# A change to a kernel

A Trainium2 kernel in raw Bass. Each change is traced through the code before it is run; then its result is given, and at the end why.

## The inputs

The reference program's inputs, by name, type and shape:

~~~text
x: float32 [100000, 32]
src: int32 [25000]
dst: int32 [25000]
edge_attr_16: float32 [25000, 16]
edge_weight: float32 [25000]
L0_gnn_kernel: float32 [16, 1024]
L0_gnn_bias: float32 [1024]
L1_gnn_W1: float32 [64, 32]
L1_gnn_b1: float32 [32]
L1_gnn_gamma1: float32 [32]
L1_gnn_beta1: float32 [32]
L1_gnn_W2: float32 [32, 32]
L1_gnn_b2: float32 [32]
L1_gnn_gamma2: float32 [32]
L1_gnn_beta2: float32 [32]
L3_gnn_beta: float32 [1]
L3_gnn_W1: float32 [32, 64]
L3_gnn_b1: float32 [64]
L3_gnn_W2: float32 [64, 32]
L3_gnn_b2: float32 [32]
~~~

## The kernel

This version passes the check below. Parts that the changes do not touch are left out, as marked.

~~~python
import concourse.bass as bass
from concourse import mybir
from contextlib import ExitStack
FP32 = mybir.dt.float32
I32 = mybir.dt.int32
F16 = mybir.dt.float16
BF16 = mybir.dt.bfloat16
ALU = mybir.AluOpType
ACT = mybir.ActivationFunctionType
AX = mybir.AxisListType
P = 128
D = 32
BOND = 16
# ... lines 14 to 19 left out
def gnn(nc, x, src, dst, attr, weight, bond_k, bond_b, w1a, b1a, g1a, be1a, w1b, b1b, g1b, be1b,
        beta3, w3a, b3a, w3b, b3b, out):
    NODES = x.shape[0]
    EDGES = src.shape[0]
    TILES = -(-EDGES // (P * 4)) * 4
    SLOTS = P * TILES
    QUADS = TILES // 4
    FULL_P = EDGES // TILES
    REST = EDGES - FULL_P * TILES
# ... lines 29 to 36 left out
    W_AT, DST_AT, X_AT = BOND, BOND + 1, BOND + 2
    ROW = X_AT + D
# ... lines 39 to 42 left out
    XROWS = 71
# ... lines 44 to 49 left out
    CHUNK = 28
    NC = TILES // CHUNK
    QUADS_C = CHUNK // 4
# ... lines 53 to 59 left out
    with ctx:
# ... lines 61 to 64 left out
        def sem(name):
            return ctx.enter_context(nc.semaphore(name))
# ... lines 67 to 69 left out
        edge_rows = dram("edge_rows", (SLOTS, ROW))
# ... lines 71 to 75 left out
        h_table = dram("h_table", (SLOTS, D))
# ... lines 77 to 81 left out
        wide_a, wide_b, wide_c = buf_ab[:, 0], buf_ab[:, 1], sb("wide_c", [P, TILES + 2, D])
        buf_a, buf_b, buf_c = (w[:, 0:TILES, :] for w in (wide_a, wide_b, wide_c))
# ... lines 84 to 86 left out
        x_live = spare[:, 0:TILES * D].rearrange("p (t d) -> p t d", d=D)
        packed = buf_ab[:, :, :, :].rearrange("p a t d -> p (a t d)")[:, 0:TILES * ROW].rearrange(
# ... lines 89 to 93 left out
        cnt, tot, run, turned_last = (early2[:, n * 896:n * 896 + w] for n, w in
                                      enumerate((LOS, LOS, LOS, 7 * P)))
# ... lines 96 to 119 left out
        src_raw = sb("src_raw", [P, TILES], I32)
# ... lines 121 to 132 left out
        live_in = live_words[:, TILES * 4:TILES * 8 + 8].rearrange("p (t k) -> p t k", k=4)
        LAST_AT, SLOT_AT, WEIGHT_AT, TAIL_AT = range(4)
# ... lines 135 to 156 left out
        mean = sb("mean", [P, TILES])
        var = sb("var", [P, TILES])
# ... lines 159 to 178 left out
        sums = sb("sums", [P, 2, D])
        bn_mean = sb("bn_mean", [P, D])
# ... lines 181 to 183 left out
        x_ring = [sb("x_ring0", [P, XROWS * D]),
                  buf_ab[:, :, :, :].rearrange("p a t d -> p (a t d)")[:, TILES * ROW:TILES * ROW + XROWS * D]]
        ps_t = [pb(f"ps_t{n}", [P, 4, P]) for n in range(2)]
        ps_u = [pb(f"ps_u{n}", [P, 2, BOND * D]) for n in range(2)]
        ps_o = [pb(f"ps_o{n}", [P, 4, P]) for n in range(2)]
        prod = x_ring[0][:, 0:2 * BOND * D].rearrange("p (t f) -> p t f", t=2)
        PART_W = CHUNK * KP // 2
        norm_parts = [wide_b.rearrange("p t d -> p (t d)")[:, n * PART_W:(n + 1) * PART_W].bitcast(BF16)
                      .rearrange("p (t n j) -> p t n j", n=PARTS, j=D) for n in range(2)]
        parts_t = [w_t[n][:, :, :].rearrange("p a b -> p (a b)").bitcast(BF16)[0:KP, :] for n in range(2)]
        ps_parts = [ps_t[n][:, 0:2, :].rearrange("p a b -> p (a b)").bitcast(BF16)[0:KP, :] for n in range(2)]
        ps_key = ps_t[0][:, 0:2, :].rearrange("p a b -> p (a b)")
        ps_small = ps_t[1][:, 0, :]
        ps_rank = ps_o[1][:, 3, 0:3]
        key_pair = (key_a, key_b)
        moves, key_turned = 0, []
        for level in range(1, ID_BITS + 1):
            moves += level < ID_BITS
            crossing = max(0, level - (SORT_C.bit_length() - 1))
            if crossing:
# ... lines 204 to 209 left out
        weight_loads = [(bn_par[:, n, :], p.partition_broadcast(P)) for n, p in enumerate((g1a, be1a, g1b, be1b))]
        weight_loads.append((beta_c[:, :], beta3.partition_broadcast(P)))
        for t in range(4):
            r = slice(32 * t, 32 * t + 32)
# ... lines 214 to 218 left out
        weight_loads += [(bias_par[:, n, :], p.partition_broadcast(P)) for n, p in enumerate((b1a, b1b))]
        for n in range(PARTS):
            r = slice(D * n, D * n + D)
            weight_loads += [(bond_in[r, :], bond_k), (bias_in[r, :], bond_b)]
        for t in range(2):
            r = slice(H2 * t, H2 * t + H2)
# ... lines 225 to 232 left out
        rows_stored = sem("rows_stored")
        weights_in = sem("weights_in")
        blocks_blank = sem("blocks_blank")
        dve_step = sem("dve_step")
        bond_step = sem("bond_step")
        to_pe = sem("to_pe")
        from_pe = sem("from_pe")
# ... lines 240 to 249 left out
        x_padded = sem("x_padded")
        padded_stored = [sem(f"padded_stored{n}") for n in range(2)]
        got_rows = sem("got_rows")
# ... lines 253 to 259 stand in the diff
        state_kept = sem("state_kept")
        zeros_made = sem("zeros_made")
        zeros_stored = sem("zeros_stored")
# ... lines 263 to 265 left out
        blanks_made = sem("blanks_made")
        blanks_stored = sem("blanks_stored")
        live_put = sem("live_put")
# ... lines 269 to 275 stand in the diff
        y_made = sem("y_made")
        y_put = sem("y_put")
        y3_back = sem("y3_back")
        centred = sem("centred")
        squared = sem("squared")
# ... lines 281 to 291 left out
        lin_used = sem("lin_used")
# ... lines 293 to 299 left out
        x_added = sem("x_added")
        x_stored = [sem(f"x_stored{n}") for n in range(2)]
        out_rows = sem("out_rows")
# ... lines 303 to 309 stand in the diff
                for q in range(QUADS + 1):
                    if q < QUADS:
                        first(q, q % 2)
                    if q:
                        second(q - 1, (q - 1) % 2)
                return
            with eng.Fori(0, LOOPS) as i:
                for j in range(LOOP + 1):
                    if j < LOOP:
                        first(i * LOOP + j, j % 2)
                    if j:
                        second(i * LOOP + j - 1, (j - 1) % 2)
            first(QUADS - 1, (QUADS - 1) % 2)
            second(QUADS - 1, (QUADS - 1) % 2)
        def no_second(q, s):
# ... lines 325 to 329 left out
            with eng.Else():
                layers(TILES)
        def quad(buf, q):
# ... lines 333 to 340 stand in the diff
        @block.sync
        def _(sp):
            def by_edge(to, of):
                full = FULL_P * TILES
                yield sp.dma_start(to[0:FULL_P, 0:TILES], of[0:full].rearrange("(p t) k -> p t k", t=TILES))
                yield sp.dma_start(to[FULL_P:P, 0:REST], of[full:EDGES].unsqueeze(0))
            sp.wait_ge(keys_blank, 1)
            for to in (src_raw, key_i):
# ... lines 349 to 370 left out
                .then_inc(last_stored, 16)
            sp.wait_ge(last_stored, 32)
            full = P * XCH * XROWS
# ... lines 374 to 381 stand in the diff
            sp.dma_start(live_table[0:SLOTS].rearrange("(p t) k -> p t k", p=P), live_in[:, 0:TILES])\
                .then_inc(blanks_stored, 16)
            sp.dma_start(live_table[SLOTS:SLOTS + 2].unsqueeze(0), live_in[0:1, 0:2]).then_inc(blanks_stored, 16)
            sp.wait_ge(zeros_made, 1)
            for table in (y2_table, y3_table):
                for n in range(4):
                    sp.dma_start(table.rearrange("(p t) d -> p (t d)", p=P)[:, n * ZEROS:(n + 1) * ZEROS],
                                 x_ring[0][:, 0:ZEROS]).then_inc(zeros_stored, 16)
            sp.wait_ge(input_ready, NC)
            sp.dma_start(by_slot(h_table), buf_a).then_inc(h_stored, 16)
            sp.wait_ge(count_known, 1)
            def layers(vw):
# ... lines 394 to 397 left out
                for to, of in ((live_in[:, 0:1], before[:, 0:1]), (live_in[:, 1:1 + vw], here),
                               (live_in[0:P - 1, vw + 1:vw + 2], after[:, 0:1]),
                               (live_in[P - 1:P, vw + 1:vw + 2], live_table[last + 1:last + 2].unsqueeze(0))):
# ... lines 401 to 403 left out
                sp.wait_ge(h_put, 16 * vw)
                sp.dma_start(buf_b, by_slot(h_table)).then_inc(h_back, 16)
                sp.wait_ge(state_made, 2)
                sp.dma_start(by_slot(x2_table), x_state).then_inc(state_stored, 16)
                sp.wait_ge(h_put, 16 * vw * 2)
                sp.dma_start(buf_a, by_slot(h_table)).then_inc(h_back, 16)
# ... lines 410 to 416 stand in the diff
                sp.dma_start(buf_a, by_slot(h_table)).then_inc(h_back, 16)
                sp.wait_ge(y3_back, 16)
            narrow_or_wide(sp, layers)
        @block.scalar
        def _(act):
# ... lines 422 to 426 left out
            def load(c):
                if c >= 2:
                    act.wait_ge(x_stored[c % 2], 16 * (c // 2))
                act.dma_start(x_ring[c % 2][:, :], x_rows(x, c)).then_inc(x_loaded[c % 2], 16)
# ... lines 431 to 440 left out
            left = x_ring[XCH % 2][0:XLEFT, 0:D]
            load(0)
            act.wait_ge(last_back, 32)
            for c in range(XCH):
                if c + 1 < XCH:
                    load(c + 1)
                pad(c, x_ring[c % 2][:, :].rearrange("p (r d) -> p r d", d=D),
                    last_sb[:, c * XROWS:(c + 1) * XROWS], x_pad[c % 2], padded_rows[c])
                act.wait_ge(x_added, c + 1)
                act.dma_start(x_rows(out, c), x_ring[c % 2][:, :]).then_inc(x_stored[c % 2], 16)
# ... lines 451 to 456 left out
            normed = [0]
            def square(part):
                act.wait_ge(centred, normed[0] + part + 1)
                of = act_parts[part]
                act.activation(of[2], of[1], ACT.Square).then_inc(squared, 1)
            def root(part):
                act.wait_ge(root_ready, normed[0] + part + 1)
                v = act_parts[part][4]
                act.activation(v, v, ACT.Sqrt, bias=eps_c[:, :], scale=1.0 / D).then_inc(rooted, 1)
            def norm(parts):
                act_parts[:] = parts
                for n in range(len(parts) + 1):
                    if n < len(parts):
                        square(n)
# ... lines 471 to 476 stand in the diff
                    act.wait_ge(centred, normed[0] + n + 1)
                    act.activation(buf_b[:, a:b], buf_c[:, a:b], ACT.Square).then_inc(squared, 1)
                act.wait_ge(root_ready, normed[0] + NC)
                act.activation(bn_scale[:, :], bn_scale[:, :], ACT.Sqrt, bias=eps_c[:, :], scale=1.0 / EDGES)\
                    .then_inc(rooted, NC)
                normed[0] += NC
            def copy_turned(stage, blocks):
                def copy(q, s):
                    act.wait_ge(turned, stage * QUADS + q + 1)
                    act.wait_ge(lin_mm, stage * QUADS + q + 1)
# ... lines 487 to 489 left out
            def hidden(q, s):
                act.wait_ge(hid_mm, q + 1)
                act.wait_ge(lin_mm, 3 * QUADS + q + 1)
# ... lines 493 to 498 left out
            act_parts[:] = NORM0
            def first_parts(n):
                a, b = CHUNKS[n]
                act.wait_ge(input_ready, n + 1)
                if n >= 2:
                    act.wait_ge(turned, QUADS_C * (n - 1))
                act.activation(norm_parts[n % 2][:, :, 0], buf_a[:, a:b], ACT.Copy).then_inc(parts_first, 1)
            def second_parts(n):
                a, b = CHUNKS[n]
                act.wait_ge(rest_made, n + 1)
                act.activation(norm_parts[n % 2][:, :, 1], buf_c[:, a:b], ACT.Copy).then_inc(parts_second, 1)
# ... lines 510 to 513 left out
            for n in range(NC + 1):
                stages = [square, root, first_parts, second_parts] if n < NC else [None] * 4
                for stage, ahead in zip(stages + [None], ((), (1, 2), (3,), (4,), (5, 6, 7))):
                    for j in ahead:
                        q = QUADS_C * (n - 1) + j
                        if 0 <= q < QUADS and (n or j == QUADS_C):
                            copy_parts(q, q % 2)
                    if stage:
                        stage(n)
            normed[0] += NC
            act.wait_ge(count_known, 1)
            def relu_chunk(n, to):
                a, b = CHUNKS[n]
                relus[0] += 1
                act.wait_ge(scaled, relus[0])
                act.activation(to[:, a:b], buf_c[:, a:b], ACT.Relu).then_inc(relu_done, 1)
            relus = [0]
            def layers(vw):
# ... lines 532 to 538 stand in the diff
                relu_chunk(0, buf_a)
                for n in range(NC):
                    if n + 1 < NC:
                        relu_chunk(n + 1, buf_a)
                    for q in range(QUADS_C * n, QUADS_C * n + QUADS_C):
                        copy(q, q % 2)
# ... lines 545 to 552 stand in the diff
                first_then_second(act, copy_turned(3, 1), hidden)
                normed[0], relus[0] = NC, 0
            narrow_or_wide(act, layers)
        @block.gpsimd
        def _(gp):
# ... lines 558 to 579 left out
            def gather(to, table, rows_at, signal):
                gp.indirect_dma_start(out=to, out_offset=None, in_=table,
                                      in_offset=bass.IndirectOffsetOnAxis(ap=rows_at, axis=0),
                                      bounds_check=table.shape[0] - 1,
                                      oob_is_err=False).then_inc(signal, 16)
            def scatter(table, rows_at, of, signal):
                gp.indirect_dma_start(out=table, in_=of, in_offset=None,
                                      out_offset=bass.IndirectOffsetOnAxis(ap=rows_at, axis=0),
                                      bounds_check=table.shape[0] - 1, oob_is_err=False).then_inc(signal, 16)
# ... lines 589 to 596 stand in the diff
            gp.wait_ge(dst_known, 1)
            for n in range(2):
                gp.wait_ge(padded_stored[n], 16 * ((XCH + 2 - n) // 2))
            for t in range(TILES):
                gather(x_dst_rows[:, t, :], nodes_x, dst_index[:, t:t + 1], got_dst[t // CHUNK])
            gp.wait_ge(blanks_stored, 32)
            gp.wait_ge(rows_listed, 1)
            for t in range(TILES):
                scatter(live_table, live_index[:, t:t + 1], live_rows[:, t, :], live_put)
            gp.wait_ge(h_stored, 16)
            gp.wait_ge(zeros_stored, 16 * 8)
            gp.wait_ge(count_known, 1)
            def layers(vw):
                gathers, puts_h, puts_y = [0], [0], [0]
                def live_word(j, at):
# ... lines 612 to 623 stand in the diff
                    gp.wait_ge(y_made, puts_y[0])
                    for j in range(vw):
                        scatter(table, live_y[:, j:j + 1], wide_b[:, j, :], y_put)
                    gp.wait_ge(y_put, 16 * vw * puts_y[0])
# ... lines 628 to 630 left out
                at_live(x_live, x1_table)
                put_h()
                gp.wait_ge(state_stored, 16 * 2)
                at_live(x_live, x2_table)
                put_h()
                gp.wait_ge(state_stored, 16 * 3)
                at_live(wide_b, y1_table)
                gp.wait_ge(y_listed, 1)
                put_y(y2_table)
                at_live(wide_b, y2_table)
                put_y(y3_table)
                at_live(wide_b, y3_table)
# ... lines 643 to 645 left out
                for t in range(TILES):
                    if t % 4 == 0:
                        gp.wait_ge(lin_used, 3 * QUADS + t // 4 + 3)
                    scatter(out, tail_index[:, t:t + 1], x_state[:, t, :], out_rows)
# ... lines 650 to 652 left out
        def _(v):
            steps = [0]
            def step(ins):
                steps[0] += 1
                ins.then_inc(dve_step, 1)
            def settle():
                v.wait_ge(dve_step, steps[0])
            def link(ins):
                step(ins)
                settle()
# ... lines 663 to 667 left out
            def over_t(a, n):
                return a.unsqueeze(1).to_broadcast([P, n, D])
            step(v.memset(key_i[:, :], NODES))
            step(v.memset(src_raw[:, :], NODES))
            settle()
# ... lines 673 to 676 left out
            step(v.memset(packed, 0.0))
            settle()
# ... lines 679 to 685 left out
            settle()
            v.sem_inc(blocks_blank, 1)
            v.sem_inc(bond_step, STEPS)
            v.sem_inc(lin_used, 2)
# ... lines 690 to 697 left out
            settle()
# ... lines 699 to 714 left out
            step(v.tensor_copy(packed[:, :, 0:BOND], attr_in))
            step(v.tensor_copy(packed[:, :, W_AT], key_prev[:, :]))
            step(v.tensor_copy(packed[:, :, DST_AT], dst_index[:, :]))
            settle()
# ... lines 719 to 799 left out
            for h in range(2):
                step(v.tensor_copy(cnt[:, h * LO_H:(h + 1) * LO_H], ps_o[h][:, :, :].rearrange(
                    "p a b -> p (a b)")[:, 0:LO_H]))
            settle()
            pe_does()
            for h in range(2):
                part = slice(h * LO_H, (h + 1) * LO_H)
                step(v.tensor_copy(tot[:, part], ps_u[1][:, h, 0:LO_H]))
            settle()
            link(v.tensor_tensor_scan(run, ones_wide, tot, -1.0, op0=ALU.mult, op1=ALU.add))
            link(v.tensor_tensor(run, run, tot, ALU.subtract))
            for h in range(2):
                part = slice(h * LO_H, (h + 1) * LO_H)
                step(v.tensor_tensor(run[:, part], run[:, part], ps_u[0][:, h, 0:LO_H], ALU.add))
            step(v.tensor_scalar(cnt, cnt, 0.0, float(NOWHERE), ALU.is_equal, ALU.mult))
            settle()
# ... lines 816 to 820 left out
            settle()
# ... lines 822 to 827 left out
            for c in range(XCH):
                v.wait_ge(x_padded, 2 * c + 2)
                ring = x_ring[c % 2][:, :].rearrange("p (r d) -> p r d", d=D)
                link(v.tensor_tensor(ring, ring, over_t(idle_row[:, :], XROWS), ALU.add))
                v.sem_inc(x_added, 1)
            v.wait_ge(x_padded, 2 * XCH + 2)
            left = x_ring[XCH % 2][0:XLEFT, 0:D]
# ... lines 835 to 838 left out
            link(v.memset(x_ring[0][:, 0:ZEROS], 0.0))
# ... lines 840 to 847 left out
            step(v.memset(live_in, NOWHERE))
            step(v.tensor_copy(mean[:, :], slot_id[:, :]))
            settle()
            step(v.memset(live_in[:, :, WEIGHT_AT], 0))
            step(v.tensor_copy(live_rows[:, :, SLOT_AT], slot_id[:, :]))
            step(v.tensor_tensor(mean[:, :], mean[:, :], is_tail[:, :], ALU.mult))
            settle()
            v.sem_inc(blanks_made, 1)
            link(v.tensor_tensor_scan(own_tail[:, ::-1], not_tail[:, ::-1], mean[:, ::-1], 0.0,
# ... lines 857 to 862 left out
            step(v.tensor_reduce(out=bn_mean[:, 0:1], in_=from_prev[:, :], op=ALU.add, axis=AX.X))
            settle()
            link(v.tensor_tensor(own_tail[:, :], from_next[:, :], live[:, :], ALU.mult))
            step(v.tensor_reduce(out=bn_mean[:, 1:2], in_=own_tail[:, :], op=ALU.add, axis=AX.X))
            settle()
            link(v.tensor_tensor(bn_mean[:, 0:1], bn_mean[:, 0:1], bn_mean[:, 1:2], ALU.max))
            link(v.tensor_scalar(counts[:, 1:2], bn_mean[:, 0:1], float(RUN), None, ALU.is_gt))
# ... lines 870 to 872 left out
            step(v.tensor_copy(live_rows.bitcast(FP32)[:, :, WEIGHT_AT], rows[:, :, W_AT]))
            settle()
            v.sem_inc(dst_known, 1)
            normed = [0]
            def centre(parts, n):
                of, to, _, m, _ = parts[n]
                link(v.tensor_reduce(out=m, in_=of, op=ALU.add, axis=AX.X))
                link(v.tensor_scalar(m, m, 1.0 / D, None, ALU.mult))
                link(v.tensor_tensor(to, of, bcast(m, D), ALU.subtract))
                v.sem_inc(centred, 1)
            def spread(parts, n):
                v.wait_ge(squared, normed[0] + n + 1)
                link(v.tensor_reduce(out=parts[n][4], in_=parts[n][2], op=ALU.add, axis=AX.X))
                v.sem_inc(root_ready, 1)
            def scale(parts, n):
                _, to, _, _, var_n = parts[n]
                v.wait_ge(rooted, normed[0] + n + 1)
                link(v.reciprocal(var_n, var_n))
                link(v.scalar_tensor_tensor(to, to, 0.0, bcast(var_n, D), ALU.max, ALU.mult))
            def layer_norm(parts):
                for n in range(len(parts) + 2):
                    if n < len(parts):
                        centre(parts, n)
                    if 1 <= n <= len(parts):
                        spread(parts, n - 1)
# ... lines 898 to 917 stand in the diff
                normed[0] += NC
                link(v.reciprocal(bn_scale[:, :], bn_scale[:, :]))
                link(v.tensor_tensor(bn_scale[:, :], bn_scale[:, :], bn_par[:, 2 * n, :], ALU.mult))
            def batch_apply(n, chunk):
                a, b = CHUNKS[chunk]
# ... lines 923 to 930 stand in the diff
                    v.tensor_tensor(buf_c[:, bass.ds(q * 4, 4), :], ps_o[s][:, 0, :].rearrange(
                        "p (t d) -> p t d", d=D), over_t(bias_par[:, stage - 1, :], 4), ALU.add)\
                        .then_inc(lin_used, 1)
                return move
            def add_carry(buf, came, ops, cols):
                if cols.stop - cols.start > RUN:
                    for d in range(D):
                        step(v.scalar_tensor_tensor(buf[:, cols, d], came[:, cols], carry[:, d:d + 1],
                                                    buf[:, cols, d], ops[0], ops[1]))
                    settle()
                else:
                    part = x_ring[0][:, 0:RUN * D].rearrange("p (t d) -> p t d", d=D)
                    link(v.tensor_tensor(part, over_t(carry[:, :], RUN), bcast(came[:, cols], D), ops[0]))
                    link(v.tensor_tensor(buf[:, cols], buf[:, cols], part, ops[1]))
            def group_prefix(buf, run, of=None, largest=False, live_sums=False):
# ... lines 946 to 950 left out
                on = on[:, 0:buf.shape[1]]
                of = buf if of is None else of
                for d in range(D):
                    step(v.tensor_tensor_scan(buf[:, :, d], on, of[:, :, d], start, op0=ops[0], op1=ops[1]))
                step(v.memset(carry_t[:, 0:1], start))
                settle()
# ... lines 957 to 961 left out
                add_carry(buf, came, ops, slice(0, run))
            def tails_back(to, of, run):
                link(v.tensor_tensor(to[:, :, :], of[:, :, :], bcast(is_tail[:, :], D), ALU.mult))
# ... lines 965 to 967 left out
                settle()
                carry_back()
                add_carry(to, from_next, (ALU.mult, ALU.add), slice(TILES - run, TILES))
            def bond_quad(q, s):
                for h in range(2):
# ... lines 973 to 975 left out
                    v.tensor_tensor(prod[:, :, :].rearrange("p t (k i) -> p t k i", k=BOND),
                                    ps_u[h][:, :, :].rearrange("p t (k i) -> p t k i", k=BOND),
                                    bcast(rows[:, bass.ds(t, 2), 0:BOND], D), ALU.mult).then_inc(bond_step, 1)
                    v.wait_ge(bond_step, done + 1)
                    v.tensor_reduce(out=buf_c[:, bass.ds(t, 2), :],
                                    in_=prod[:, :, :].rearrange("p t (k i) -> p t i k", k=BOND),
                                    op=ALU.add, axis=AX.X).then_inc(bond_step, 1)
                    v.wait_ge(bond_step, done + 2)
                v.wait_ge(lin_mm, q + 3)
                v.tensor_tensor(quad(buf_c, q), quad(buf_c, q), ps_o[s][:, 0, :], ALU.add)\
# ... lines 986 to 988 left out
            for n in range(PARTS):
                step(v.tensor_copy(bond_parts[:, n:n + 1, :], w))
                step(v.tensor_copy(bias_parts[:, n:n + 1, :], b))
                settle()
                if n + 1 < PARTS:
                    step(v.tensor_tensor(w, w, bond_parts[:, n:n + 1, :], ALU.subtract))
                    step(v.tensor_tensor(b, b, bias_parts[:, n:n + 1, :], ALU.subtract))
                    settle()
            v.wait_ge(zeros_stored, 16 * 8)
            def rest(n):
                a, b = CHUNKS[n]
                v.wait_ge(parts_first, n + 1)
                link(v.tensor_tensor(buf_c[:, a:b], buf_a[:, a:b], norm_parts[n % 2][:, :, 0], ALU.subtract))
                v.sem_inc(rest_made, 1)
            def third_parts(n):
                a, b = CHUNKS[n]
                v.wait_ge(parts_second, n + 1)
                link(v.tensor_tensor(norm_parts[n % 2][:, :, 2], buf_c[:, a:b], norm_parts[n % 2][:, :, 1],
                                     ALU.subtract))
                v.sem_inc(parts_made, 1)
            def scale_first(n):
                scale(NORM0, n)
                v.sem_inc(input_ready, 1)
            def list_live():
                step(v.tensor_copy(live_rows[:, :, LAST_AT], x_dst_rows[:, :, D]))
                step(v.tensor_scalar(own_tail[:, :], x_dst_rows[:, :, D], float(SLOTS), None, ALU.is_lt))
                settle()
# ... lines 1016 to 1019 left out
                link(v.tensor_tensor(bn_mean[:, 0:1], ps_rank[:, 0:1], counts[:, 0:1], ALU.subtract))
                link(v.tensor_scalar(own_tail[:, :], own_tail[:, :], bn_mean[:, 0:1], float(NOWHERE),
# ... lines 1022 to 1025 left out
                link(v.tensor_scalar(bn_mean[:, 0:1], ps_rank[:, 1:2], float(P * NARROW), None, ALU.is_gt))
                link(v.tensor_scalar(bn_mean[:, 1:2], ps_rank[:, 2:3], 0.0, None, ALU.is_gt))
                link(v.tensor_tensor(wide_i[0:1, :], bn_mean[0:1, 0:1], bn_mean[0:1, 1:2], ALU.add))
                v.sem_inc(count_known, 1)
            for n in range(NC + 1):
                if n < NC:
                    v.wait_ge(got_dst[n], 16 * CHUNK)
                    centre(NORM0, n)
                if n == LISTED_IN:
                    v.wait_ge(got_dst[NC - 1], 16 * CHUNK)
                    list_live()
                stages = (lambda n: spread(NORM0, n), scale_first, rest, third_parts, lambda n: None)
                for stage, quads in zip(stages, ((0, 1), (2,), (3,), (4,), (5, 6))):
                    for j in quads:
                        q = QUADS_C * (n - 1) + j
                        if n:
                            bond_quad(q, q % 2)
                    if n < NC:
                        stage(n)
            normed[0] += NC
            v.sem_inc(lin_used, QUADS)
            v.wait_ge(h_stored, 16)
# ... lines 1048 to 1056 stand in the diff
                link(v.memset(x_live[:, 0:vw], 0.0))
                v.sem_inc(blanked, 1)
                tails_back(buf_b, buf_a, run)
                v.sem_inc(state_spread, 1)
                v.wait_ge(live_back, 16 * 4)
                before, here, after = (live_in[:, n:n + vw, TAIL_AT] for n in range(3))
                step(v.tensor_tensor(live_goes[:, 0:vw], here, before, ALU.is_equal))
                step(v.tensor_tensor(live[:, 0:vw], here, after, ALU.is_equal))
                settle()
# ... lines 1066 to 1069 left out
                settle()
                v.sem_inc(y_listed, 1)
                link(v.tensor_copy(wide[:, :], live_from[:, vw - 1:vw].to_broadcast([P, D])))
                pe_does()
                link(v.tensor_copy(live_whole[:, :], ps_small[0:D, :]))
# ... lines 1075 to 1095 stand in the diff
                v.wait_ge(relu_done, 2 * NC)
# ... lines 1097 to 1120 stand in the diff
                link(v.tensor_scalar(buf_a, buf_a, 0.0, MSG_EPS, ALU.max, ALU.add))
                link(v.tensor_scalar(buf_b, buf_a, beta_c[:, :], None, ALU.mult))
                group_prefix(buf_c, run, of=buf_b, largest=True)
                tails_back(buf_d, buf_c, run)
                for a, b in CHUNKS:
                    link(v.tensor_tensor(buf_b[:, a:b], buf_b[:, a:b], buf_d[:, a:b], ALU.subtract))
                    v.sem_inc(exp_ready, 1)
                for n, (a, b) in enumerate(CHUNKS):
                    v.wait_ge(exp_done, n + 1)
                    step(v.tensor_tensor(buf_a[:, a:b], buf_a[:, a:b], buf_b[:, a:b], ALU.mult))
                settle()
                group_prefix(buf_a, run)
                group_prefix(buf_b, run)
                def divide(n):
                    a, b = CHUNKS[n]
                    link(v.tensor_scalar(buf_b[:, a:b], buf_b[:, a:b], 1e-30, None, ALU.max))
                    link(v.reciprocal(buf_b[:, a:b], buf_b[:, a:b]))
                    link(v.tensor_tensor(buf_a[:, a:b], buf_a[:, a:b], buf_b[:, a:b], ALU.mult))
                    v.sem_inc(input_ready, 1)
                def add_quad(q, s):
                    v.wait_ge(lin_mm, 3 * QUADS + q + 3)
                    v.tensor_tensor(quad(x_state, q), quad(x_state, q), ps_o[s][:, 0, :], ALU.add)\
                        .then_inc(lin_used, 1)
                divide(0)
                for n in range(NC):
                    if n + 1 < NC:
                        divide(n + 1)
                    for q in range(QUADS_C * n, QUADS_C * n + QUADS_C):
                        add_quad(q, q % 2)
                small[0], steps[0], normed[0] = started
            started = (small[0], steps[0], normed[0])
            narrow_or_wide(v, layers)
        @block.tensor
        def _(pe):
# ... lines 1155 to 1168 left out
            def group_carry(buf, last=TILES - 1):
                turn_wide(buf[:, last, :])
                turn_back(carry_t[:, 0:P])
            def tail_carry(buf):
                turn_wide(buf[:, 0, :])
                turn_back(carry_t[:, 1:P + 1])
            def over_edges():
                asked()
                pe.matmul(ps_small[:, 0:D], ones[:, :], sums[:, 0, :], start=True, stop=False)
                pe.matmul(ps_small[:, 0:D], ones_full[:, :], sums[:, 1, :], start=False, stop=True)\
                    .then_inc(from_pe, 1)
            def turn(stage, *bufs):
                def one(q, s):
                    pe.wait_ge(copied, stage * QUADS + q + 1)
                    for n, buf in enumerate(bufs):
                        last = pe.transpose(ps_t[s][:, n, :], quad(buf, q), ident[:, :])
                    last.then_inc(turned, 1)
                return one
            def turn_chunks(stage, signal, before):
                def one(q, s):
                    if q % QUADS_C == 0:
                        pe.wait_ge(signal, before + q // QUADS_C + 1)
                    turn(stage, buf_a)(q, s)
                return one
            def ready(stage, q):
                pe.wait_ge(copied, stage * QUADS + q + 3)
                if stage:
                    pe.wait_ge(lin_used, stage * QUADS + q + 1)
            def turn_parts(q, s):
                if q % QUADS_C == 0:
                    pe.wait_ge(parts_made, q // QUADS_C + 1)
                pe.wait_ge(copied, q + 1)
                for t in range(4):
                    parts = norm_parts[q // QUADS_C % 2][:, 4 * q % CHUNK + t].rearrange("p n j -> p (n j)")
                    last = pe.transpose(ps_parts[s][:, t * P:(t + 1) * P], parts, ident_half[:, :])
                last.then_inc(turned, 1)
            def bond_products(q, s):
                ready(0, q)
                for h in range(2):
                    pe.wait_ge(bond_step, STEPS * q + 1 + 2 * h)
                    for t in range(2):
                        norm = parts_t[s][:, (2 * h + t) * P:(2 * h + t + 1) * P]
                        for n in range(PARTS):
                            last = pe.matmul(ps_u[h][:, t, :], norm, bond_parts[:, n, :],
# ... lines 1213 to 1215 left out
                for t in range(4):
                    norm = parts_t[s][:, t * P:(t + 1) * P]
                    for n in range(PARTS):
                        last = pe.matmul(ps_o[s][:, 0, D * t:D * t + D], norm, bias_parts[:, n, :],
                                         start=n + t == 0, stop=n + t == PARTS + 2)
                last.then_inc(lin_mm, 1)
            def pair_products(q, s):
                ready(1, q)
                pe.matmul(ps_o[s][:, 0, :], w_t[s][:, 0, :], w1s_bd[:, :], start=True, stop=False)
                pe.matmul(ps_o[s][:, 0, :], w_t[s][:, 1, :], w1d_bd[:, :], start=False, stop=True)\
                    .then_inc(lin_mm, 1)
            def second_products(q, s):
                ready(2, q)
                pe.matmul(ps_o[s][:, 0, :], w_t[s][:, 0, :], w2_bd[:, :], start=True, stop=True)\
                    .then_inc(lin_mm, 1)
            def mlp_products(q, s):
                ready(3, q)
                pe.wait_ge(hid_done, q + 1)
                for u in range(2):
                    r = slice(64 * u, 64 * u + 64)
# ... lines 1236 to 1238 left out
                pe.matmul(ps_o[s][:, 0, :], ones[0:1, :], b3b_row[:, :], start=True, stop=False)
                for u in range(2):
                    last = pe.matmul(ps_o[s][:, 0, H2 * u:H2 * u + H2], r_t[s][:, u, :], w3b_bd[:, :],
# ... lines 1242 to 1250 left out
            def count(t, s, start=False, stop=False):
                pe.wait_ge(hot_made, 2 * t + 2)
                for h in range(2):
                    last = pe.matmul(ps_o[h][:, :, :].rearrange("p a b -> p (a b)")[:, 0:LO_H], hot_hi[s][:, :],
# ... lines 1255 to 1277 left out
            asked()
            pe.matmul(ps_small[:, 0:D], rb3a_w[:, :], w3b_bd[0:H2, 0:D], start=True, stop=False)
            pe.matmul(ps_small[:, 0:D], ones[0:1, :], b3b_row[:, 0:D], start=False, stop=True).then_inc(from_pe, 1)
            turn_wide(wide[:, :])
            turn_back(carry_t[:, 1:P + 1])
            def count_then_turn(q, s):
                if q == QUADS_C * (LISTED_IN - 1) + 1:
                    asked()
                    pe.matmul(ps_rank[:, 0:1], upper[:, :], counts[:, 0:1], start=True, stop=True)
                    pe.matmul(ps_rank[:, 1:3], ones[:, :], counts[:, :], start=True, stop=True)\
                        .then_inc(from_pe, 1)
                turn_parts(q, s)
            first_then_second(None, count_then_turn, bond_products)
            pe.wait_ge(count_known, 1)
            def layers(vw):
                group_carry(buf_c)
                tail_carry(buf_b)
                turn_wide(wide[:, :])
                pe.wait_ge(input_ready, NC + 1)
                first_then_second(None, turn(1, buf_a, buf_b), pair_products)
                over_edges()
                over_edges()
                first_then_second(None, turn_chunks(2, relu_done, 0), second_products)
                over_edges()
                over_edges()
                group_carry(buf_c)
                group_carry(buf_c)
                for _ in range(2):
                    group_carry(wide_b, vw - 1)
                group_carry(buf_c)
                tail_carry(buf_d)
                group_carry(buf_a)
                group_carry(buf_b)
                first_then_second(None, turn_chunks(3, input_ready, NC + 1), mlp_products)
# ... lines 1312 to 1335 left out
~~~

## The check

Each version is built for the chip and then run in the instruction-level simulator with its race detector on. The run must end, and the outputs must be finite and agree with the reference within bounds. A version can fail by a data race, a semaphore race, a deadlock, NaN or inf, wrong values, a read of memory that it has not written, or a refusal by the build. The simulator fills memory that was never written with NaN and refuses most reads of bytes that still belong to an earlier tile.

## Change 1, to the kernel above

~~~diff
--- before.py
+++ after.py
@@ -253,7 +253,7 @@
         dst_known = sem("dst_known")
         last_known = sem("last_known")
         got_dst = [sem(f"got_dst{c}") for c in range(NC)]
-        got_xs = sem("got_xs")
+        got_src = [sem(f"got_src{c}") for c in range(NC)]
         state_made = sem("state_made")
         state_stored = sem("state_stored")
         state_spread = sem("state_spread")
@@ -269,7 +269,7 @@
         live_back = sem("live_back")
         blanked = sem("blanked")
         y_listed = sem("y_listed")
-        got_live = sem("got_live")
+        got_live = [sem(f"got_live{n}") for n in range(2)]
         h_made = sem("h_made")
         h_put = sem("h_put")
         h_back = sem("h_back")
@@ -303,7 +303,7 @@
         final_made = sem("final_made")
         block = ctx.enter_context(nc.Block())
         CHUNKS = [(t, t + CHUNK) for t in range(0, TILES, CHUNK)]
-        LISTED_IN = NC - 2
+        LISTED_IN = NC - 3
         STEPS = 5
         def first_then_second(eng, first, second):
             if eng is None:
@@ -333,8 +333,10 @@
             return buf[:, bass.ds(q * 4, 4), :].rearrange("p t d -> p (t d)")
         def slots_norm(of, to, sq):
             return [(of[:, a:b], to[:, a:b], sq[:, a:b], mean[:, a:b], var[:, a:b]) for a, b in CHUNKS]
+        def halves(vw):
+            return slice(0, vw // 2), slice(vw // 2, vw)
         def live_norm(vw):
-            return [tuple(a[:, 0:vw] for a in (x_live, wide_b, wide_c, mean, var))]
+            return [tuple(a[:, half] for a in (x_live, wide_b, wide_c, mean, var)) for half in halves(vw)]
         NORM0 = slots_norm(x_dst, buf_a, buf_c)
         def bcast(a, n):
             return a.unsqueeze(len(a.shape)).to_broadcast(list(a.shape) + [n])
@@ -374,8 +376,10 @@
             sp.dma_start(last_sb[:, :], node_last[0:full].rearrange("(p r) -> p r", p=P)).then_inc(last_back, 16)
             sp.dma_start(last_left[:, :], node_last[full:NODES].unsqueeze(1)).then_inc(last_back, 16)
             sp.wait_ge(packed_done, 1)
-            sp.wait_ge(got_xs, 16 * TILES)
-            sp.dma_start(edge_rows.rearrange("(p t) r -> p t r", p=P), packed).then_inc(rows_stored, 16)
+            for (a, b), got in zip(CHUNKS, got_src):
+                sp.wait_ge(got, 16 * CHUNK)
+                sp.dma_start(edge_rows.rearrange("(p t) r -> p t r", p=P)[:, a:b], packed[:, a:b])\
+                    .then_inc(rows_stored, 16)
             def by_slot(table):
                 return table.rearrange("(p t) d -> p t d", p=P)
             sp.wait_ge(blanks_made, 1)
@@ -410,7 +414,7 @@
                 sp.wait_ge(state_made, 3)
                 sp.dma_start(by_slot(y1_table), buf_c).then_inc(state_stored, 16)
                 sp.wait_ge(y_put, 16 * vw * 2)
-                sp.wait_ge(h_made, 3)
+                sp.wait_ge(h_made, 6)
                 sp.wait_ge(state_stored, 16 * 3)
                 sp.dma_start(buf_c, by_slot(y3_table)).then_inc(y3_back, 16)
                 sp.wait_ge(h_put, 16 * vw * 3)
@@ -471,6 +475,12 @@
                     if n:
                         root(n - 1)
                 normed[0] += len(parts)
+            def norm_halves(vw):
+                act_parts[:] = live_norm(vw)
+                for n in range(2):
+                    square(n)
+                    root(n)
+                normed[0] += 2
             act_parts = []
             def edge_norm():
                 for n, (a, b) in enumerate(CHUNKS):
@@ -532,7 +542,7 @@
                 act.wait_ge(state_spread, 1)
                 act.activation(x_state, buf_b, ACT.Copy).then_inc(state_kept, 1)
                 norm(slots_norm(x_state, buf_a, buf_c))
-                norm(live_norm(vw))
+                norm_halves(vw)
                 first_then_second(act, copy_turned(1, 2), no_second)
                 edge_norm()
                 copy = copy_turned(2, 1)
@@ -545,8 +555,8 @@
                 edge_norm()
                 for n in range(NC):
                     relu_chunk(n, buf_c)
-                norm(live_norm(vw))
-                norm(live_norm(vw))
+                norm_halves(vw)
+                norm_halves(vw)
                 for n, (a, b) in enumerate(CHUNKS):
                     act.wait_ge(exp_ready, n + 1)
                     act.activation(buf_b[:, a:b], buf_b[:, a:b], ACT.Exp).then_inc(exp_done, 1)
@@ -589,8 +599,8 @@
             gp.wait_ge(edges_blank, 1)
             gp.wait_ge(src_in, 16 * 4)
             for t in range(TILES):
-                gather(packed[:, t, X_AT:ROW], x, src_raw[:, t:t + 1], got_xs)
-            gp.wait_ge(rows_stored, 16)
+                gather(packed[:, t, X_AT:ROW], x, src_raw[:, t:t + 1], got_src[t // CHUNK])
+            gp.wait_ge(rows_stored, 16 * NC)
             gp.wait_ge(src_known, 1)
             for t in range(TILES):
                 gather(rows[:, t, :], edge_rows, row_index[:, t:t + 1], got_rows)
@@ -612,12 +622,13 @@
                     return live_in[:, 1 + j, at:at + 1]
                 def at_live(buf, table):
                     for j in range(vw):
-                        gather(buf[:, j, :], table, live_word(j, LAST_AT), got_live)
+                        gather(buf[:, j, :], table, live_word(j, LAST_AT), got_live[j // (vw // 2)])
                 def put_h():
                     puts_h[0] += 1
-                    gp.wait_ge(h_made, puts_h[0])
-                    for j in range(vw):
-                        scatter(h_table, live_word(j, SLOT_AT), wide_b[:, j, :], h_put)
+                    for n, half in enumerate(halves(vw)):
+                        gp.wait_ge(h_made, 2 * puts_h[0] + n - 1)
+                        for j in range(half.start, half.stop):
+                            scatter(h_table, live_word(j, SLOT_AT), wide_b[:, j, :], h_put)
                     gp.wait_ge(h_put, 16 * vw * puts_h[0])
                 def put_y(table):
                     puts_y[0] += 1
@@ -898,20 +909,34 @@
                     if n >= 2:
                         scale(parts, n - 2)
                 normed[0] += len(parts)
-            def over_edges(buf):
-                by_channel = buf[:, :, :].rearrange("p t d -> p d t")
-                step(v.tensor_reduce(out=sums[:, 0, :], in_=by_channel[:, :, 0:REST], op=ALU.add, axis=AX.X))
-                step(v.tensor_reduce(out=sums[:, 1, :], in_=by_channel[:, :, REST:TILES], op=ALU.add, axis=AX.X))
+            edges = sorted({a for a, _ in CHUNKS} | {REST, TILES})
+            PIECES = list(zip(edges, edges[1:]))
+            HEAD = edges.index(REST)
+            piece_sums = x_ring[0][:, 0:D * len(PIECES)].rearrange("p (d n) -> p d n", d=D)
+            def sum_chunk(buf, chunk):
+                for n, (a, b) in enumerate(PIECES):
+                    if CHUNKS[chunk][0] <= a < CHUNKS[chunk][1]:
+                        step(v.tensor_reduce(out=piece_sums[:, :, n], in_=buf[:, a:b, :].rearrange("p t d -> p d t"),
+                                             op=ALU.add, axis=AX.X))
+            def over_edges():
+                settle()
+                step(v.tensor_reduce(out=sums[:, 0, :], in_=piece_sums[:, :, 0:HEAD], op=ALU.add, axis=AX.X))
+                step(v.tensor_reduce(out=sums[:, 1, :], in_=piece_sums[:, :, HEAD:], op=ALU.add, axis=AX.X))
                 settle()
                 pe_does()
             def batch_scale(n):
-                over_edges(buf_c)
+                over_edges()
                 link(v.tensor_scalar(bn_mean[:, :], ps_small[:, 0:D], 1.0 / EDGES, None, ALU.mult))
-                for a, b in CHUNKS:
-                    link(v.tensor_tensor(buf_c[:, a:b], buf_c[:, a:b], over_t(bn_mean[:, :], b - a), ALU.subtract))
-                    v.sem_inc(centred, 1)
-                v.wait_ge(squared, normed[0] + NC)
-                over_edges(buf_b)
+                for c in range(NC + 1):
+                    if c < NC:
+                        a, b = CHUNKS[c]
+                        link(v.tensor_tensor(buf_c[:, a:b], buf_c[:, a:b], over_t(bn_mean[:, :], b - a),
+                                             ALU.subtract))
+                        v.sem_inc(centred, 1)
+                    if c:
+                        v.wait_ge(squared, normed[0] + c)
+                        sum_chunk(buf_b, c - 1)
+                over_edges()
                 link(v.tensor_copy(bn_scale[:, :], ps_small[:, 0:D]))
                 v.sem_inc(root_ready, NC)
                 v.wait_ge(rooted, normed[0] + NC)
@@ -923,8 +948,11 @@
                 link(v.tensor_tensor(buf_c[:, a:b], buf_c[:, a:b], over_t(bn_scale[:, :], b - a), ALU.mult))
                 link(v.tensor_tensor(buf_c[:, a:b], buf_c[:, a:b], over_t(bn_par[:, 2 * n + 1, :], b - a), ALU.add))
                 v.sem_inc(scaled, 1)
-            def settle_takes(stage):
-                v.wait_ge(lin_used, (stage + 1) * QUADS + 2)
+            def take_chunk(stage, n):
+                for q in range(QUADS_C * n, QUADS_C * n + QUADS_C):
+                    take(stage)(q, q % 2)
+                v.wait_ge(lin_used, stage * QUADS + QUADS_C * (n + 1) + 2)
+                sum_chunk(buf_c, n)
             def take(stage):
                 def move(q, s):
                     v.wait_ge(lin_mm, stage * QUADS + q + 3)
@@ -1048,9 +1076,25 @@
             def layers(vw):
                 run = RUN if vw == NARROW else TILES
                 passes = [0]
-                def live_arrived():
+                def as_live_arrive(take_half):
                     passes[0] += 1
-                    v.wait_ge(got_live, 16 * vw * passes[0])
+                    for n, half in enumerate(halves(vw)):
+                        v.wait_ge(got_live[n], 16 * (vw // 2) * passes[0])
+                        take_half(n, half)
+                def norm_live(n, half):
+                    parts = live_norm(vw)
+                    centre(parts, n)
+                    spread(parts, n)
+                    scale(parts, n)
+                    normed[0] += n * len(parts)
+                    v.sem_inc(h_made, 1)
+                def weigh_live(n, half):
+                    link(v.tensor_tensor(wide_b[:, half], wide_b[:, half],
+                                         bcast(live_weight[:, half], D), ALU.mult))
+                def add_and_norm_live(n, half):
+                    link(v.tensor_tensor(x_live[:, half], x_live[:, half], wide_b[:, half], ALU.add))
+                    norm_live(n, half)
+                live_weight = live_in.bitcast(FP32)[:, 1:1 + vw, WEIGHT_AT]
                 group_prefix(buf_c, run)
                 link(v.tensor_tensor(buf_a, x_src, buf_c, ALU.add))
                 v.sem_inc(state_made, 1)
@@ -1075,21 +1119,18 @@
                 v.wait_ge(state_kept, 1)
                 v.wait_ge(state_stored, 16)
                 layer_norm(slots_norm(x_state, buf_a, buf_c))
-                live_arrived()
-                layer_norm(live_norm(vw))
-                v.sem_inc(h_made, 1)
+                as_live_arrive(norm_live)
                 v.wait_ge(h_back, 16)
                 v.sem_inc(input_ready, 1)
-                first_then_second(v, no_second, take(1))
-                settle_takes(1)
+                for n in range(NC):
+                    take_chunk(1, n)
                 batch_scale(0)
                 batch_apply(0, 0)
+                batch_apply(0, 1)
                 for n in range(NC):
-                    if n + 1 < NC:
-                        batch_apply(0, n + 1)
-                    for q in range(QUADS_C * n, QUADS_C * n + QUADS_C):
-                        take(2)(q, q % 2)
-                settle_takes(2)
+                    if n + 2 < NC:
+                        batch_apply(0, n + 2)
+                    take_chunk(2, n)
                 batch_scale(1)
                 for n in range(NC):
                     batch_apply(1, n)
@@ -1097,24 +1138,17 @@
                 group_prefix(buf_c, run)
                 link(v.tensor_tensor(x_state, x_state, buf_c, ALU.add))
                 v.sem_inc(state_made, 1)
-                live_arrived()
-                layer_norm(live_norm(vw))
-                v.sem_inc(h_made, 1)
+                as_live_arrive(norm_live)
                 v.wait_ge(h_back, 32)
                 link(v.tensor_tensor(buf_c, buf_a, bcast(weight_s[:, :], D), ALU.mult))
                 group_prefix(buf_c, run)
                 v.sem_inc(state_made, 1)
                 for turn in range(2):
-                    live_arrived()
-                    link(v.tensor_tensor(wide_b[:, 0:vw], wide_b[:, 0:vw],
-                                         bcast(live_in.bitcast(FP32)[:, 1:1 + vw, WEIGHT_AT], D), ALU.mult))
+                    as_live_arrive(weigh_live)
                     group_prefix(wide_b[:, 0:vw], vw, live_sums=True)
                     v.sem_inc(y_made, 1)
-                live_arrived()
-                link(v.tensor_tensor(x_live[:, 0:vw], x_live[:, 0:vw], wide_b[:, 0:vw], ALU.add))
                 v.wait_ge(state_stored, 16 * 3)
-                layer_norm(live_norm(vw))
-                v.sem_inc(h_made, 1)
+                as_live_arrive(add_and_norm_live)
                 v.wait_ge(y3_back, 16)
                 link(v.tensor_tensor(x_state, x_state, buf_c, ALU.add))
                 v.wait_ge(h_back, 48)
~~~

### Trace

1. Hunks in order.
   - `got_xs` becomes `got_src[NC]`, and `got_live` becomes two semaphores.
   - `LISTED_IN` goes from `NC - 2` to `NC - 3`. It is read by the DVE chunk loop and by PE's `count_then_turn`.
   - `halves` is new, and `live_norm` returns two parts.
   - SP stores `packed` to `edge_rows` per chunk. The `h_made` wait goes from 3 to 6.
   - ACT gains `norm_halves`, used three times.
   - Pool signals `got_src[t // CHUNK]`, waits `rows_stored` 16*NC, and gathers and scatters by halves.
   - DVE adds `piece_sums` in `x_ring[0]`, `sum_chunk` and `take_chunk`, and interleaves the square sums.
   - DVE replaces `live_arrived` by `as_live_arrive`.

2. Sizes. `x_ring[1]` must fit in `buf_ab`: 50T + 2272 <= 64(T + 2), so T = `TILES` >= 154. `first_then_second` runs LOOPS*LOOP quads and then `QUADS - 1`, so QUADS - 1 = LOOPS*LOOP. The static buffer choice `j % 2` matches q % 2 across trips only for an even LOOP. QUADS = 7*NC is therefore odd, and NC is odd. The bound gives NC >= 6, hence at least 7. NC = 7, QUADS = 49 is used for the numbers; the parity argument needs only an odd NC.

3. Chunked store. Can SP read columns still arriving? Chunk c waits `got_src[c]` for 16*28 = 448, the full count of its 28 gathers, and later gathers write other columns. Pool waits `rows_stored` 112 before gathering from `edge_rows`, the total of all seven stores. A partial mix of completions cannot reach 112. Printed DVE work that reuses this memory as `buf_a` waits for `got_dst`, which Pool issues later. Closed.

4. Live halves. Pass k needs 16*(vw//2)*k on each semaphore. There are five gathers (x1, x2, y1, y2, y3) and five `as_live_arrive` calls. Pool starts pass 2 only after `put_h` waited `h_made` 2, and passes 4 and 5 only after `y_made`, so no later pass fills an earlier count. An odd NARROW would give index 2; its line is left out. TILES = 28*NC is even.

5. `h_made`. `put_h` waits 2k + n - 1: 1,2, then 3,4, then 5,6. `norm_live` increments once per half. SP's 6 means both halves of the third norm are finished with `wide_c`, so loading `buf_c` is safe. While Pool scatters half 0 of `wide_b`, DVE writes only half 1. Closed.

6. ACT/DVE counts. `norm_halves` does square 0, root 0, square 1, root 1. DVE does centre, spread, scale for part 0 and then part 1. `normed[0] += n * len(parts)` adds 0 and then 2, as ACT adds 2. Across the layer both add NC, 2, NC, NC, 2, 2. Closed.

7. `weigh_live` touches only the arrived half, and `live_weight` is a view of `live_in` whose words were awaited by `live_back`. In the fifth pass the `state_stored` 48 wait now stands before the first half, so ACT's squares in `wide_c` cannot overwrite the y1 source. Closed.

8. Piece sums. Edges are 0, 28, ..., TILES plus REST. Each piece stays in one chunk, and HEAD splits at REST, matching `ones` and `ones_full`. At most 8 pieces take 256 of the 2272 words in `x_ring[0]`. Earlier `prod` use ends with waits on `bond_step`, `part` uses are linked, and the zero DMAs are awaited by `zeros_stored` 128. Every column is written before `over_edges` settles and reads it. Closed.

9. `take_chunk`. `lin_used` is 2 + QUADS before stage 1. After stage 1 chunk 0 it is 2 + 49 + 7 = 58, exactly the wait. Chunk 3 gives 79, and chunk 6 gives 100. Stage 2 ends at 149. In `batch_scale`, c = 1 waits `squared` + 1 before summing chunk 0, and c = 7 waits + 7. PE still sees two requests per scale.

10. Look-ahead. PE must turn quad 7 before multiplying quad 6, which needs `relu_done` 2. DVE has applied chunks 0, 1 and 2 before `take_chunk(2, 0)`, so this cannot stall. At the last chunks all applies are done. Closed.

11. `LISTED_IN` = 4. DVE finishes `bond_quad(20)` at n = 3, then at n = 4 runs `centre`, waits `got_dst[6]` and calls `list_live` before `bond_quad(21)`. PE's test is q == 7*3 + 1 = 22. PE has issued `bond_products(20)` after turning quad 21, so DVE can reach the request. No deadlock.

12. Which bank holds the ranks? `ps_rank = ps_o[1][:, 3, 0:3]`. `ps_o[1]` is [P, 4, 128] fp32, 2048 bytes, one whole bank. At q = 22 PE writes `ps_rank` with `.then_inc(from_pe, 1)`, turns quad 22, then runs `bond_products(21, 1)`. That writes `ps_o[1][:, 0, ...]`, the same bank. In the earlier version `LISTED_IN` = 5 gave q = 29, and the next product was `bond_products(28, 0)` in `ps_o[0]`. The parity has flipped.

13. Does anything hold `bond_products(21)` until DVE has read `ps_rank`?
   - `ready(0, 21)` waits only `copied` 24, because `if stage:` skips `lin_used`. That is the copy of quad 21 if `copied` starts at 2, as the +3 pattern suggests. ACT issues it as j = 7 at n = 3, with no dependence on `list_live`.
   - The `bond_step` waits are 5*21 + 1 = 106 and 108. The semaphore starts at STEPS = 5, and each `bond_quad` adds 5 (STEPS; four are printed), so it is already 5 + 21*5 = 110 after `bond_quad(20)`. Both waits pass at once.
   - `turn_parts(22)` waits `copied` 23, and `parts_made` was met at quad 21.
   - In the earlier version `bond_products(29)`, the next `ps_o[1]` writer, needed 146 while `bond_step` stood at 5 + 28*5 = 145. It had to follow the first step of `bond_quad(28)`, after `list_live`. That guard is gone.

14. What does DVE do meanwhile? After `from_pe` it reads `ps_rank[:, 0:1]`, runs further linked operations, then reads `ps_rank[:, 1:2]` and `ps_rank[:, 2:3]`, and only then increments `count_known`. PE waits for `count_known` only after all quads. Lines 1213 to 1215 lie inside `bond_products`, but the `ps_o` reuse they would protect is already covered by the 5q + 1 wait. PE's writes to `ps_o[1]` and these DVE reads are therefore unordered.

15. Do disjoint columns excuse it? The products write columns 0 to 127 and the ranks sit at 384 to 386. The Trainium skill's PSUM page says that a TensorE write and a VectorE read of one bank and quadrant collide even at disjoint columns, and it asks for a semaphore guard by bank. Both sides span all quadrants. `start=True` clears only bits, so the rank data itself is not erased; the fault is the bank conflict.

16. Weighing. Store chunks, halves, counts and piece sums all close. The moved listing point makes the next product use the bank of `ps_rank` with no wait between, on every schedule. The forecast is a data race in the form of a PSUM bank conflict, with some doubt over whether the check sees disjoint columns of a bank.

Verdict before the run: it fails with a data race (chance of passing: 21 in 100).

### Result

The version failed with a data race.

~~~text
PsumBankConflict: PSUM bank conflict (core 0): DVE READ(ps_o1) and the earlier PE WRITE(ps_o1) both use PSUM bank 7, partitions 0-31, and nothing orders them: the earlier instruction is PE instruction #1050 and engine DVE is only synchronized with PE instructions through #1031.
Prior Instruction I-18879 :  PE Matmult out=[dt.float32@ps_o1_set:[[512, 128], [1, 32]]] in=[dt.bfloat16@bias_parts_set+64:[[96, 96], [1, 32]], dt.bfloat16@w_t1_set:[[512, 96], [1, 128]]] start_tensor_calc=False stop_tensor_calc=False tile_size=(128, 128) tile_position=(0, 0) 
Current Instruction I-14157 : DVE TensorTensor wait:S[from_pe]>=22 out=[dt.float32@bn_mean_set:[[32, 128], [1, 1]]] in=[dt.float32@ps_o1_set+384:[[512, 128], [1, 1]], dt.float32@counts_set:[[2, 128], [1, 1]]] op=AluOpType.subtract  update:S[dve_step]++1
~~~

## Trying a fix

Steps 12 to 15 found it: PE #1050 is a bias product of an odd quad, likely 21, writing `ps_o[1]`; the DVE subtract waiting `from_pe` 22 reads `ps_rank` at +384. `LISTED_IN = NC - 3` flipped the parity; moving `ps_rank` to `ps_o[0]` flips it back and keeps the earlier listing.

~~~diff
--- before.py
+++ after.py
@@ -195,5 +195,5 @@
         ps_key = ps_t[0][:, 0:2, :].rearrange("p a b -> p (a b)")
         ps_small = ps_t[1][:, 0, :]
-        ps_rank = ps_o[1][:, 3, 0:3]
+        ps_rank = ps_o[0][:, 3, 0:3]
         key_pair = (key_a, key_b)
         moves, key_turned = 0, []
~~~

With NC = 7, product 21 now uses the other bank. Product 22, the next writer of `ps_o[0]`, needs `bond_step` 111 while it stands at 110, so it follows `list_live`. `bond_quad(20)` read `ps_o[0]` before the request, as quad 27 read `ps_o[1]` before the change. Columns and space are unchanged. The remaining risk is a left-out use of the bank, or a second fault that this early stop hid. Chance of passing: 86 in 100.

The patched version passed the check.

The run confirms that the rank bank was the only fault this check met; the patched version was not run on a chip. The patch cures it with no wait added, and the earlier listing is kept. The value 110 rests partly on a left-out fifth `bond_step` increment per quad, which the forecast states as settled; 111 follows from the printed wait. The fixed `ps_o[0]` must be chosen again if `LISTED_IN` changes parity.

## Why change 1 failed

The rule comes from the message and from the Trainium skill's PSUM page: a TensorE write and a VectorE read of one bank and quadrant need an order between them, even at disjoint columns. On a chip the overlap raises an error and can corrupt the read.

Before the change, the next writer of the rank bank was `bond_products(29, 1)`. It had to wait for the first step of `bond_quad(28)`, which DVE reaches only after `list_live`.

The trace in hindsight. Steps 12 and 13 decided it, and both hold. Step 16 doubted whether the check sees disjoint columns of a bank; the message settles that it does. Step 13 rested partly on left-out lines, for the fifth `bond_step` increment and the start value of `copied`; NC = 7 was inferred in step 2.

To carry over. When a one-off PSUM result borrows a bank from a double-buffered pipeline and its point in the loop moves, recompute which buffer parity the next product writes, and whether that product's semaphore wait can pass before the result is read.
